# A change to a kernel

A Trainium2 kernel in Tile. Each change is traced through the code before it is run; then its result is given, and at the end why.

## The inputs

From the reference program:

~~~python
kernel_name = 'mk_metaformer_d2_conv_nhwc128_524ca1'
~~~

The reference program's inputs, by name, type and shape:

~~~text
x: float32 [4, 64, 64, 128]
L0_conv_w_qkv: float32 [128, 384]
L0_conv_w_out: float32 [128, 128]
L0_conv_b_out: float32 [128]
L0_ffn_W: float32 [128, 128]
L0_ffn_V: float32 [128, 128]
L0_ffn_gamma: float32 [128]
L0_ffn_beta: float32 [128]
L1_conv_in_proj_w: float32 [512, 128]
L1_conv_conv_w: float32 [256, 1, 3, 3]
L1_conv_conv_b: float32 [256]
L1_conv_x_proj_w: float32 [4, 40, 256]
L1_conv_dt_proj_w: float32 [4, 256, 8]
L1_conv_dt_proj_b: float32 [4, 256]
L1_conv_A_logs: float32 [1024, 16]
L1_conv_Ds: float32 [1024]
L1_conv_norm_g: float32 [256]
L1_conv_norm_b: float32 [256]
L1_conv_out_proj_w: float32 [128, 256]
L1_ffn_gate_w: float32 [64, 128]
L1_ffn_gate_b: float32 [64]
L1_ffn_weight1: float32 [64, 129, 512]
L1_ffn_weight2: float32 [64, 513, 128]
~~~

## The kernel

This version passes the check below. Parts that the changes do not touch are left out, as marked.

~~~python
from contextlib import ExitStack
import concourse.bass as bass
import concourse.tile as tile
from concourse import mybir
from concourse._compat import with_exitstack
from concourse.masks import make_identity
F32 = mybir.dt.float32
AF = mybir.ActivationFunctionType
ALU = mybir.AluOpType
AX = mybir.AxisListType
PSUM = bass.MemoryType.PSUM
DRAM = bass.MemoryType.DRAM
P = 128
B, HW, C = 4, 64, 128
L = HW * HW
CH = 512
NCH = L // CH
RPC = CH // HW
HEADS, DH = 4, 32
D, N, R, K = 256, 16, 8, 4
ND = D // P
NB, BLOCK = 4, 125
DT_ROWS = 0, 96
LP = -(-L // BLOCK) * BLOCK
# ... lines 25 to 29 left out
MOST = 20.0
# ... lines 31 to 40 left out
    mean = ps.tile([P, CH], F32, tag="mm", name="ln_mean")
# ... lines 42 to 48 left out
    var = ps.tile([P, CH], F32, tag="mm", name="ln_var")
# ... lines 50 to 52 left out
    nc.scalar.activation(sd, var, AF.Sqrt, bias=eps)
# ... lines 54 to 56 left out
class Norms:
    def __init__(self, nc, cst, ident, channels, banks=4):
# ... lines 59 to 61 left out
        self.row = cst.tile([P, NCH // 4, P], F32, name="norm_row")
        for a in range(NCH // 4):
            nc.vector.memset(self.mean_at[:, a, a : a + 1], 1.0 / channels)
            for g in range(4):
                rows = slice(32 * g, 32 * g + 32)
                at = 32 * g + a
# ... lines 68 to 71 left out
        return ps.tile([P, CH], F32, tag="norm", name="norm_var", bufs=bufs)
# ... lines 73 to 76 left out
            mean = ps.tile([P, CH], F32, tag="mm", name="norm_mean_ps", bufs=self.banks)
# ... lines 78 to 91 left out
    def end(self, work, var, eps):
        r = work.tile([P, CH], F32, tag="norm_r", name="norm_r")
        self.nc.scalar.activation(r, var, AF.Sqrt, bias=eps)
        self.nc.vector.reciprocal(r, r)
        return r
    def scale(self, ps, r, a, centred):
        nc = self.nc
        step = 4 if self.banks > 3 else 2
        for first in range(0, 4, step):
# ... lines 101 to 103 left out
                each[g] = ps.tile([P, CH], F32, tag="mm", name="norm_each", bufs=self.banks)
# ... lines 105 to 108 left out
def constant(nc, pool, value, name, shape=(P, 1)):
# ... lines 110 to 126 left out
def attention_of_small(ctx, tc, a, x1, flag):
    nc = tc.nc
    cst = ctx.enter_context(tc.tile_pool(name="at_c", bufs=1))
    NJ = L // P
    RING = 8
# ... lines 132 to 134 left out
    ident = cst.tile([P, P], F32, name="ident")
# ... lines 136 to 147 left out
    largest = cst.tile([P, 3, B], F32, name="largest")
# ... lines 149 to 160 left out
    def prepare(b, ln_b, r, big, work, ps):
# ... lines 162 to 164 left out
        sums = work.tile([P, 2, NCH], F32, tag="sums", name="sums")
# ... lines 166 to 181 left out
        norm = work.tile([P, 4, 2], F32, tag="norm", name="norm")
# ... lines 183 to 198 left out
    def attend(stream, work, ps):
        ring = work.tile([P, RING * HEADS, CH], F32, tag="ring", name="ring", bufs=1)
# ... lines 201 to 204 left out
        def scores(tag, size):
# ... lines 206 to 226 left out
            at = 0
# ... lines 228 to 302 left out
        def halves(limit):
            n = 0
            while n < limit and state["halves"] > 0 and ready:
                half = state["half"]
                if n and half == 0 and ready[0][1] == 0:
                    break
                tile = ready[0]
                weighted(half, *tile)
                whole = tile[1] == 0
                if half or whole:
                    ready.pop(0)
                state["half"] = 0 if whole else 1 - half
                state["halves"] -= 4 if whole else 2
                n += 2 if whole else 1
            return n
# ... lines 318 to 320 left out
        turn = 0
# ... lines 322 to 361 left out
    ):
# ... lines 363 to 371 left out
        bound = cst.tile([P, 1], F32, name="bound")
# ... lines 373 to 401 left out
def attention_of_any(ctx, tc, a, x1):
    nc = tc.nc
    cst = ctx.enter_context(tc.tile_pool(name="at_c", bufs=1))
    big = ctx.enter_context(tc.tile_pool(name="at_b", bufs=2))
    work = ctx.enter_context(tc.tile_pool(name="at_w", bufs=2))
    dram = ctx.enter_context(tc.tile_pool(name="at_d", bufs=2, space=DRAM))
    ps = ctx.enter_context(tc.tile_pool(name="at_p", bufs=2, space=PSUM))
    ident = cst.tile([P, P], F32, name="ident")
# ... lines 410 to 417 left out
    NJ = L // P
# ... lines 419 to 425 left out
    def heads(b, p, ln):
# ... lines 427 to 431 left out
        ):
            t = big.tile([P, L], F32, tag=name, name=f"{name}_{b}_{p}")
            sums = work.tile([P, NCH], F32, tag="sums", name="sums")
            for c in range(NCH):
                pt = ps.tile([P, CH], F32, tag="mm", name="qk_ps")
# ... lines 437 to 442 left out
            norm = work.tile([P, 4], F32, tag="norm", name="norm")
# ... lines 444 to 457 left out
            pt = ps.tile([P, 8, 2, DH], F32, tag="mm", name="v_ps")
# ... lines 459 to 468 left out
    def attend(b, p, x, q, k, v):
        part = work.tile([P, 2, NJ, NCH], F32, tag="part", name="part", bufs=1)
# ... lines 471 to 483 left out
        nc.vector.tensor_reduce(top, part, AX.X, ALU.max, negate=True)
        for i in range(2):
            pt = ps.tile([P, CH], F32, tag="mm", name="top_ps")
# ... lines 487 to 530 left out
            pt = ps.tile([P, CH], F32, tag="mm", name="o_ps")
# ... lines 532 to 555 left out
def rnn(ctx, tc, a, x1, x2):
    nc = tc.nc
    cst = ctx.enter_context(tc.tile_pool(name="rn_c", bufs=1))
    ident = cst.tile([P, P], F32, name="ident")
# ... lines 560 to 570 left out
    work = ctx.enter_context(tc.tile_pool(name="rn_w", bufs=2))
# ... lines 572 to 584 left out
    with tc.tile_pool(name="rn_p", bufs=2, space=PSUM) as ps:
        pt = ps.tile([P, CH], F32, tag="one", name="guess_ps", bufs=1)
# ... lines 587 to 589 left out
        for c in range(NCH):
            for b in range(B):
                nc.scalar.activation(
# ... lines 593 to 595 left out
                    bias=guess,
# ... lines 597 to 621 left out
        most = cst.tile([P, 1], F32, name="most")
        nc.vector.reduce_max(most, moved, axis=AX.X)
        pt = ps.tile([P, CH], F32, tag="one", name="most_ps", bufs=1)
        nc.tensor.matmul(pt[0:1, :P], most, ident, start=True, stop=True)
        far = cst.tile([1, 1], F32, name="far")
# ... lines 627 to 631 left out
def rnn_inputs(ctx, tc, a, x1, ident, eps5, z, stats):
    nc = tc.nc
    cst = ctx.enter_context(tc.tile_pool(name="ri_c", bufs=1))
    work = ctx.enter_context(tc.tile_pool(name="ri_w", bufs=2))
    ps = ctx.enter_context(tc.tile_pool(name="ri_p", bufs=2, space=PSUM))
    norms = Norms(nc, cst, ident, C)
    w_ffn = loaded(nc, cst, a["w_ffn"], "w_ffn")
    def centred(b):
        ln = work.tile([P, L], F32, tag="ln", name="ln_o")
        var = norms.begin(ps, 2)
        for n in range(NCH // 4):
            xs = []
            for c in range(4 * n, 4 * n + 4):
                x = work.tile([P, CH], F32, tag="x", name="x_wx", bufs=8)
                nc.sync.dma_start(x, x1[b][:, chunk(c)])
                xs.append([x])
            norms.centre(ps, work, var, n, xs, [[ln[:, chunk(4 * n + g)]] for g in range(4)])
        return ln, norms.end(work, var, eps5)
    ahead = centred(0)
    for b in range(B):
# ... lines 652 to 654 left out
        for c in range(NCH):
            if c % 4 == 0:
                norms.scale(ps, r, c // 4, [[ln[:, chunk(c + g)]] for g in range(4)])
            pt = ps.tile([P, CH], F32, tag="wx", name="wx_ps")
            nc.tensor.matmul(pt, w_ffn, ln[:, chunk(c)], start=True, stop=True)
            nc.scalar.copy(z[:, b, chunk(c)], pt)
            nc.vector.bn_stats(stats[:, b * NCH + c, :], z[:, b, chunk(c)])
def one_by_one(tc, ident, vt, z, y, x1, x2):
# ... lines 663 to 666 left out
    ):
# ... lines 668 to 670 left out
        for c in range(L // steps):
            pt = ps.tile([P, steps, B], F32, tag="step", name="step")
            nc.tensor.matmul(
# ... lines 674 to 678 left out
                skip_group_check=True,
            )
            for s in range(steps):
                t = c * steps + s
                nc.tensor.matmul(
# ... lines 684 to 688 left out
                    skip_group_check=True,
# ... lines 690 to 698 left out
def selective_scan(ctx, tc, a, x2, x3):
# ... lines 700 to 706 left out
    us, ys = stored("u"), stored("y")
# ... lines 708 to 711 left out
    scan_inputs(tc, a, x2, us, gates)
# ... lines 713 to 715 left out
    scans(tc, a, us, ys, flag)
    with tc.If(nc.values_load(flag) > 0):
        scans(tc, a, us, ys, None)
    scan_outputs(tc, a, x2, ys, gates, x3)
@with_exitstack
def scan_inputs(ctx, tc, a, x2, us, gates):
    nc = tc.nc
    cst = ctx.enter_context(tc.tile_pool(name="si_c", bufs=1))
    big = ctx.enter_context(tc.tile_pool(name="si_b", bufs=1))
    work = ctx.enter_context(tc.tile_pool(name="si_w", bufs=2))
    ps = ctx.enter_context(tc.tile_pool(name="si_p", bufs=3, space=PSUM))
    ident = cst.tile([P, P], F32, name="ident")
    make_identity(nc, ident)
    norms = Norms(nc, cst, ident, C, banks=3)
    eps6 = constant(nc, cst, 1e-6, "eps6")
    w_in = loaded(nc, cst, a["w_in"], "w_in")
    w_conv = loaded(nc, cst, a["w_conv"], "w_conv")
    zeros = constant(nc, cst, 0.0, "zeros", (P, LP - L))
# ... lines 734 to 736 left out
    ident32 = cst.tile([P, 32], F32, name="ident32")
    b_conv = cst.tile([P, ND, 4], F32, name="b_conv")
    for i in range(4):
        rows = slice(32 * i, 32 * i + 32)
        nc.vector.tensor_copy(ident32[rows], ident[rows, rows])
        nc.sync.dma_start(b_conv[rows], a["b_conv"].rearrange("(r j) h -> j h r", j=32))
    diag = cst.tile([P, ND, 9, 32], F32, name="diag")
    for h in range(ND):
        for n in range(9):
            nc.vector.tensor_scalar_mul(diag[:, h, n, :], ident32, w_conv[:, h, n : n + 1])
    def centred(b):
        ln = big.tile([P, L], F32, tag="ln", name=f"ln_{b}", bufs=2)
        var = norms.begin(ps, 1)
        for n in range(NCH // 4):
            xs = []
            for c in range(4 * n, 4 * n + 4):
                x = work.tile([P, CH], F32, tag="x", name="x", bufs=6)
                nc.sync.dma_start(x, x2[b][:, chunk(c)])
                xs.append([x])
            yield
            yield
            norms.centre(ps, work, var, n, xs, [[ln[:, chunk(4 * n + g)]] for g in range(4)])
            yield
            yield
        centres[b] = ln, norms.end(work, var, eps6)
    def projected(b):
        ln, r = centres[b]
        xin = xins[b] = big.tile([P, ND, L], F32, tag="xin", name=f"xin_{b}", bufs=2)
        for c in range(NCH):
            if c % 4 == 0:
                norms.scale(ps, r, c // 4, [[ln[:, chunk(c + g)]] for g in range(4)])
            z = work.tile([P, ND, CH], F32, tag="z", name="z")
            for h in range(2 * ND):
                pt = ps.tile([P, CH], F32, tag="mm", name="in_ps")
                nc.tensor.matmul(
                    pt, w_in[:, h * P : (h + 1) * P], ln[:, chunk(c)], start=True, stop=True
# ... lines 773 to 778 left out
            yield
    def convolved(b):
        for h in range(ND):
            u = big.tile([P, L], F32, tag="u", name=f"u_{b}", bufs=2)
            image = xins[b][:, h, :].rearrange("p (h w) -> p h w", w=HW)
            for c0 in range(0, NCH, 4):
                if b == images[-1] and c0:
                    pt = [ps.tile([P, CH], F32, tag="mm", name="conv_ps") for _ in range(3)]
                    pt.append(ps.tile([P, CH], F32, tag="norm", name="conv_ps", bufs=1))
# ... lines 788 to 790 left out
                for n, (dy, dx) in enumerate(taps):
                    left, right = max(0, -dx), min(HW, HW - dx)
                    for i in range(4):
                        first = (c0 + i) * RPC
                        top, end = max(first, -dy), min(first + RPC, HW - dy)
                        for r in range(4):
                            rows = slice(32 * r, 32 * r + 32)
                            to = pt[r][32 * i : 32 * i + 32, :].rearrange("p (h w) -> p h w", w=HW)
                            nc.tensor.matmul(
                                to[:, top - first : end - first, left:right],
                                diag[rows, h, 3 * (dy + 1) + dx + 1, :],
                                image[rows, top + dy : end + dy, left + dx : right + dx],
# ... lines 803 to 805 left out
                for r in range(4):
                    for i in range(4):
                        rows = slice(32 * i, 32 * i + 32)
                        nc.scalar.activation(
# ... lines 810 to 812 left out
                            bias=b_conv[rows, h, r : r + 1],
                        )
                yield
# ... lines 816 to 820 left out
            for o, t in enumerate((u, by_columns)):
                nc.sync.dma_start(us[b][o][:, h, :L], t)
                nc.sync.dma_start(us[b][o][:, h, L:], zeros)
    centres, xins = {}, {}
    images = list(range(B))[::-1]
    for _ in centred(images[0]):
        pass
    for nth in range(-1, B):
        others = [
            step(images[n])
            for step, n in ((projected, nth + 1), (centred, nth + 2))
            if n < B
        ]
        for _ in convolved(images[nth]) if nth >= 0 else range(ND * NCH // 4):
            for _ in range(2):
                for other in others:
                    next(other, None)
        for other in others:
            for _ in other:
                pass
@with_exitstack
def scans(ctx, tc, a, us, ys, flag):
    nc = tc.nc
    cst = ctx.enter_context(tc.tile_pool(name="sc_c", bufs=1))
    work = ctx.enter_context(tc.tile_pool(name="sc_w", bufs=2))
    dram = ctx.enter_context(tc.tile_pool(name="sc_d", bufs=4, space=DRAM))
    ps = ctx.enter_context(tc.tile_pool(name="sc_p", bufs=2, space=PSUM))
    T, W, NS, Q = BLOCK, NB * BLOCK, 4, N // 4
    JB = LP // T
# ... lines 850 to 856 stand in the diff
    C_RING = 8
    SKIP = CH - LANE
# ... lines 859 to 871 stand in the diff
    nc.vector.reduce_sum(one, ident[:, R : R + 1 + DT_ROWS[1] : DT_ROWS[1]], axis=AX.X)
    for h, row in enumerate(DT_ROWS):
        nc.sync.dma_start(w_dt[row : row + R + 1], a["w_dt"][:, :, h * P : (h + 1) * P])
    ds = loaded(nc, cst, a["ds"], "ds")
    na = loaded(nc, cst, a["a_logs"], "a_logs")
    nc.scalar.activation(na, na, AF.Exp)
# ... lines 878 to 886 stand in the diff
    products = cst.tile([P, RINGS[2] * 2 * LANE], F32, name="products")
    slots = {id(ring): n for ring, n in zip((decays, states, products), RINGS)}
    zeros = constant(nc, cst, 0.0, "zeros", (P, P))
    dbs = [ps.tile([P, 2 * CH], F32, tag=f"db{i}", name=f"db{i}", bufs=1) for i in range(2)]
    for db in dbs:
        nc.vector.memset(db[:, SKIP : SKIP + 2 * LANE], 0.0)
        ones = bass.AP(db.tensor, db.offset + SKIP, [db.ap[0], [S, 4 * ND + 1], [1, 1]])
        nc.vector.memset(ones, 1.0)
    if flag is None:
        most = constant(nc, cst, MOST, "most")
# ... lines 897 to 915 stand in the diff
            self.back = k >= 2
            self.blocks = list(range(NB))[:: -1 if self.back else 1]
            begin = JB - 1 if self.back else 0
            self.begins = [i for i in range(NB) if (w * NB + i) % JB == begin]
            self.pieces = []
            for b in range(B):
                first, end = max(w * W, b * LP), min(w * W + W, (b + 1) * LP)
                if first < end:
                    self.pieces.append(
                        (b, slice(first - b * LP, end - b * LP), slice(first - w * W, end - w * W))
                    )
            self.data = slice(0, T) if self.back else slice(2, 2 + T)
            self.into = T + 1 if self.back else 1
            self.at = 1 if self.back else 2
            self.outof = 0 if self.back else T + 1
        def order(self, ap):
            return backwards(ap) if self.back else ap
    STEP = (T - 32) // (NS - 1)
    assert STEP * (NS - 1) + 32 == T <= 32 * NS
    def quartered(of, to, turned):
        for half in range(2) if turned else (None,):
            i = NB if half is None else NB // 2
            yield (
                to if half is None else to[:, :, 2 * half : 2 * half + 2],
                bass.AP(
                    of.tensor,
                    of.offset + (0 if half is None else (2 - 2 * half) * T),
# ... lines 943 to 963 stand in the diff
            xd[64 : 64 + N].rearrange("n (i t) -> n i t", i=NB),
        )
        yield -29
# ... lines 967 to 987 stand in the diff
        yield -21
# ... lines 989 to 1001 stand in the diff
        yield -15
# ... lines 1003 to 1009 stand in the diff
        for turn, i in ((-14, 0), (-13, 2)):
            yield turn
            nc.vector.tensor_mul(
                v.b_diag[:, i : i + 2].rearrange("p s n t -> p (s n) t"),
                b_ps[:, i : i + 2]
                .rearrange("p s (n o) -> p (s n) o", o=1)
                .to_broadcast([P, 2 * N, 32]),
                ident32.rearrange("p (o t) -> p o t", o=1).to_broadcast([P, 2 * N, 32]),
            )
            h = i // 2
# ... lines 1020 to 1038 stand in the diff
            self.start = NB * g + g % 2
            self.tiles = []
        def decay(self, n):
            v = self.v
            at = 4 * self.q + n
            scale = na[:, v.k, self.h, at : at + 1]
            to, dt = window_of(decays, slice(0, P), self, n, v.at, v.dt[:, self.h])
            nc.scalar.activation(to, dt, AF.Exp, scale=scale)
    class Tile:
        def __init__(self, p, pair, nth):
            self.p, self.pair, self.nth = p, pair, nth
            self.v, self.q = pair[0].v, pair[0].q
            self.block = self.v.blocks[nth]
            self.c_at = p % C_RING * 4 * T
        def load(self):
            nc.sync.dma_start(
                c_ring[:, self.c_at : self.c_at + 4 * T],
                self.v.c_rows[self.block, 4 * self.q : 4 * self.q + 4, :]
                .rearrange("(o n) t -> o (n t)", o=1)
                .to_broadcast([P, 4 * T]),
# ... lines 1059 to 1065 stand in the diff
                nc.vector.memset(self.edge(self.db[:, SKIP:], v.into), 0.0)
            for s in range(NS):
                for h in range(ND):
                    first = 32 * ((self.block + 2 * h) % 4)
                    rows = slice(first, first + 32)
                    bank = self.db[:, SKIP + h * LANE :][:, :LANE]
                    to = v.at + STEP * s
                    b = v.b_other if h else v.b_diag
                    nc.tensor.matmul(
                        bank.rearrange("p (n t) -> p n t", n=4)[:, :, to : to + 32],
                        v.dtu[rows, h, s, :],
                        b[rows, s, 4 * self.q : 4 * self.q + 4, :],
# ... lines 1078 to 1087 stand in the diff
        def slot(self, ring, shift=0):
            at = slot_of(ring, self) + shift
            return ring[:, at : at + 2 * LANE]
        def scan(self):
            order = self.v.order
            shift = 1 if self.v.back else 0
            nc.vector.tensor_tensor_scan(
                order(self.slot(states)),
                order(self.slot(decays, shift)),
                order(self.db[:, SKIP + shift :][:, : 2 * LANE]),
# ... lines 1098 to 1101 left out
        def carry(self):
            if self.nth < NB - 1:
                later = self.pair[0].tiles[self.nth + 1]
            elif self.pair[0].g + Q < len(pairs):
                later = pairs[self.pair[0].g + Q][0].tiles[0]
            else:
                return
            if later.block in later.v.begins:
                last = zeros[:, : 4 * ND].rearrange("p (h n) -> p h n", h=ND)
            else:
                last = self.edge(self.slot(states), self.v.outof)
            nc.scalar.copy(self.edge(later.slot(decays), later.v.into), last)
        def times_c(self):
            first = c_ring[:, self.c_at :]
            c = bass.AP(
                c_ring.tensor, first.offset, [first.ap[0], [0, ND], [T, 4], [1, T]]
            )
            h, to = (
                self.slot(ring).rearrange("p (l n t) -> p l n t", n=4, t=S)[
                    :, :, :, self.v.data
                ]
# ... lines 1123 to 1162 stand in the diff
            v = Window(k, w)
            todo.append(v)
            for q in range(Q):
                pair = [Group(v, h, q, len(pairs)) for h in range(ND)]
                pairs.append(pair)
                for nth in range(NB):
                    t = Tile(pair[0].start + 2 * nth, pair, nth)
                    at[t.p] = t
                    for g in pair:
                        g.tiles.append(t)
    BEFORE = 40
    with tc.manual_schedule():
# ... lines 1175 to 1181 stand in the diff
                running.append(v)
            for v in list(running):
                while v.goes_on is not None and p - v.starts >= v.goes_on:
                    v.goes_on = next(v.steps, None)
                if v.goes_on is None:
                    running.remove(v)
        def decay(p):
            for g, which in exponentials.get(p % TILES, ()):
                g += p // TILES * Q
                if g in range(len(pairs)):
                    for n in which:
                        pairs[g][n // 4].decay(n % 4)
# ... lines 1194 to 1201 left out
            13: [(4, (3, 4, 5))],
            14: [(4, (6, 7))],
            15: [(5, (0, 1))],
            0: [(1, (2, 3, 4))],
            1: [(1, (5, 6, 7))],
        }
        def before(p):
            w, turn = divmod(p - 13, TILES)
            if turn or w not in range(len(todo)) or todo[w].k == 3:
                return
# ... lines 1212 to 1231 stand in the diff
        def finished(p):
            w, turn = divmod(p - 25, TILES)
            if turn == 0 and w in range(len(todo)):
                finish(todo[w])
        for p in range(-BEFORE, max(at) + 12):
            finished(p)
            if p + 1 in at:
                at[p + 1].fill()
            if p - 1 in at:
                at[p - 1].carry()
            if p in at:
                at[p].scan()
            sums(p)
            if p in at:
                at[p].times_c()
            if p + 5 in at:
                at[p + 5].load()
            before(p)
            decay(p)
            projections(p)
# ... lines 1252 to 1260 stand in the diff
    nc = tc.nc
    cst = ctx.enter_context(tc.tile_pool(name="so_c", bufs=1))
    work = ctx.enter_context(tc.tile_pool(name="so_w", bufs=2))
    ps = ctx.enter_context(tc.tile_pool(name="so_p", bufs=4, space=PSUM))
    ident = cst.tile([P, P], F32, name="ident")
    make_identity(nc, ident)
    norms = Norms(nc, cst, ident, D)
    eps5 = constant(nc, cst, 1e-5, "eps5")
    norm = loaded(nc, cst, a["norm"], "norm")
    w_out = loaded(nc, cst, a["w_out"], "w_out")
    def centred(b):
        by_columns = work.tile([P, ND, L], F32, tag="yc", name=f"yc_{b}", bufs=1)
        nc.sync.dma_start(by_columns, ys[b][1][:, :, :L])
        other = by_columns.rearrange("p d (w h) -> p d h w", w=HW)
        t = work.tile([P, ND, L], F32, tag="t", name=f"ln_y_{b}")
        var = norms.begin(ps, 2)
        for n in range(NCH // 4):
            yn = []
            for c in range(4 * n, 4 * n + 4):
                y = work.tile([P, ND, CH], F32, tag="y", name="y", bufs=5)
                nc.sync.dma_start(y, ys[b][0][:, :, chunk(c)])
                for h in range(ND):
                    rows = y[:, h].rearrange("p (h w) -> p h w", w=HW)
                    nc.vector.tensor_add(rows, rows, other[:, h, c * RPC : (c + 1) * RPC, :])
                yn.append([y[:, h] for h in range(ND)])
# ... lines 1286 to 1293 left out
        return t, norms.end(work, var, eps5)
    ahead = centred(0)
    for b in range(B):
# ... lines 1297 to 1299 left out
        for c in range(NCH):
            t = ln[:, :, chunk(c)]
            if c % 4 == 0:
                norms.scale(
# ... lines 1304 to 1307 left out
            for h in range(ND):
                nc.scalar.activation(
                    t[:, h, :],
                    t[:, h, :],
                    AF.Identity,
                    scale=norm[:, 0, h : h + 1],
                    bias=norm[:, 1, h : h + 1],
# ... lines 1315 to 1317 left out
            for h in range(ND):
                nc.tensor.matmul(
                    pt, w_out[:, h, :], t[:, h, :], start=h == 0, stop=h == ND - 1
# ... lines 1321 to 1326 left out
def experts(ctx, tc, a, x3, out):
    nc = tc.nc
    cst = ctx.enter_context(tc.tile_pool(name="ex_c", bufs=1))
    big = ctx.enter_context(tc.tile_pool(name="ex_b", bufs=1))
    work = ctx.enter_context(tc.tile_pool(name="ex_w", bufs=2))
    ps = ctx.enter_context(tc.tile_pool(name="ex_p", bufs=4, space=PSUM))
    dram = ctx.enter_context(tc.tile_pool(name="ex_d", bufs=1, space=DRAM))
    ident = cst.tile([P, P], F32, name="ident")
    make_identity(nc, ident)
    norms = Norms(nc, cst, ident, C)
# ... lines 1337 to 1346 left out
    for pair in range(B // 2):
        lns = []
        logits = passing.tile([P, L], F32, tag="logits", name="logits")
        for i in range(2):
            b = 2 * pair + i
            x = big.tile([P, L], F32, tag=f"x{b}", name=f"x_{b}")
            nc.sync.dma_start(x, x3[b])
            xs.append(x)
            ln = passing.tile([P, L], F32, tag=f"ln{i}", name=f"ln_{b}")
            lns.append(ln)
# ... lines 1357 to 1362 left out
            r = norms.end(work, var, eps5)
            rows = slice(E * i, E * i + E)
            for c in range(NCH):
                if c % 4 == 0:
                    norms.scale(ps, r, c // 4, views[c // 2 + 1])
                pt = ps.tile([P, CH], F32, tag="mm", name="gate_ps")
# ... lines 1369 to 1371 left out
        nc.vector.tensor_reduce(t[:, 0:1], logits, AX.X, ALU.max, negate=True)
        nc.scalar.activation(logits, logits, AF.Exp, bias=t[:, 0:1], accum_out=t[:, 1:2])
# ... lines 1374 to 1377 left out
        kept = big.tile([P, L], F32, tag=f"kept{pair}", name=f"kept_{pair}")
        nc.vector.match_replace(kept, top, logits, 0.0)
        nc.vector.tensor_sub(kept, logits, kept)
        chosen.append(kept)
        accs = [ps.tile([P, E], F32, tag="acc", name="pool_ps", bufs=2) for _ in range(2)]
        for g in range(L // CH):
# ... lines 1384 to 1388 left out
            for i in range(2):
                pl = ps.tile([P, 4, P], F32, tag="mm", name="ln_t_ps")
# ... lines 1391 to 1393 left out
                nc.scalar.copy(sl, pl)
# ... lines 1395 to 1403 left out
        for i in range(2):
            nc.vector.tensor_copy(pooled[:, :, 2 * pair + i], accs[i])
    G, AHEAD = 4, 6
# ... lines 1407 to 1422 left out
    outs = cst.tile([P, SETS, C], F32, name="outs")
    hidden = {}
    def first_layer(s):
        pt = ps.tile([P, HID], F32, tag="mm", name="h_ps")
# ... lines 1427 to 1437 left out
    def turned(s, h):
        pt = ps.tile([P, NHC, G, 32], F32, tag="mm", name="h_t_ps")
        for n in range(NHC):
            nc.tensor.transpose(
                pt[:, n].rearrange("p g b -> p (g b)"), h[:, n : HID : NHC], ident
            )
        t = work.tile([P, NHC, G, 32], F32, tag="hidden", name="hidden", bufs=3)
        bias = b1[:, :, G * s : G * s + G].rearrange("p n (g o) -> p n g o", o=1)
        nc.vector.tensor_add(t, pt, bias.to_broadcast([P, NHC, G, 32]))
        nc.scalar.activation(t, t, AF.Gelu)
        hidden[s] = t
    def second_layer(s):
        pt = ps.tile([P, C], F32, tag="mw", name="e_ps", bufs=1)
# ... lines 1451 to 1460 left out
        nc.scalar.copy(outs[:, s, :], pt)
    hs = {}
    for s in range(SETS + 2):
# ... lines 1464 to 1467 left out
        if 0 <= s - 1 < SETS:
            turned(s - 1, hs.pop(s - 1))
        if 0 <= s - 2 < SETS:
            second_layer(s - 2)
    turned_outs = dram.tile([P, SETS, C], F32, name="turned_outs")
    nc.sync.dma_start(turned_outs, outs)
    by_expert = []
    for pair in range(B // 2):
        t = work.tile([P, C], F32, tag="by_expert", name="by_expert")
        for i in range(2):
            for g in range(G):
                row = 32 * g + 2 * pair + i
                nc.sync.dma_start(t[E * i + g : E * i + E : G, :], turned_outs[row])
        nc.vector.tensor_add(t, t, b2)
        by_expert.append(t)
    for pair in range(B // 2):
        for c in range(NCH):
            pos = []
            for i in range(2):
                rows = slice(E * i, E * i + E)
                po = ps.tile([P, CH], F32, tag="mm", name="scatter_ps")
                nc.tensor.matmul(
                    po, by_expert[pair][rows], chosen[pair][rows, chunk(c)], start=True, stop=True
                )
                pos.append(po)
            for i in range(2):
                b = 2 * pair + i
# ... lines 1495 to 1508 left out
def laid_out(i):
    import numpy as np
    def heads_of(w):
        w = w.reshape(C, 2, 2, DH)
        return np.concatenate([w, np.zeros_like(w)], axis=3).reshape(C, 2, P)
    def each_head(w):
        pair = heads_of(w)
        out = np.zeros((C, 2, 2, P), w.dtype)
        out[:, :, 0, : P // 2] = pair[:, :, : P // 2]
        out[:, :, 1, P // 2 :] = pair[:, :, P // 2 :]
        return out
    def apart(w):
        out = np.zeros((K, P, D), w.dtype)
        out[:, 32 : 32 + N], out[:, 64 : 64 + N] = w[:, R : R + N], w[:, R + N :]
# ... lines 1523 to 1530 stand in the diff
    gate_b = i["L1_ffn_gate_b"]
    arrays = {
        "x": i["x"].reshape(B * L, C).T,
        "wq": qkv[:, :C],
        "wk": qkv[:, C : 2 * C],
        "wv": qkv[:, 2 * C :],
        "wo": i["L0_conv_w_out"],
        "wq_each": each_head(qkv[:, :C]),
        "wk_pairs": heads_of(qkv[:, C : 2 * C]),
        "wo_pairs": i["L0_conv_w_out"].reshape(2, 2 * DH, C).transpose(1, 0, 2),
        "bo": i["L0_conv_b_out"].reshape(C, 1),
# ... lines 1542 to 1548 stand in the diff
        "w_dt": np.concatenate(
            [i["L1_conv_dt_proj_w"].transpose(2, 0, 1), i["L1_conv_dt_proj_b"][None]], axis=0
# ... lines 1551 to 1560 stand in the diff
        "w2": w2[:, :HID, :].reshape(E, P, NHC * C).transpose(1, 0, 2),
        "b1": w1[:, C, :].reshape(E, P, NHC).transpose(1, 2, 0),
        "b2": np.concatenate([w2[:, HID, :], w2[:, HID, :]], axis=0),
    }
    return {k: np.ascontiguousarray(v) for k, v in arrays.items()}
def kernel(**inputs):
    import numpy as np
    import concourse.bacc as bacc
    from concourse.bass_utils import run_bass_kernel_spmd
    arrays = laid_out({k: np.asarray(v) for k, v in inputs.items()})
    nc = bacc.Bacc("TRN2", target_bir_lowering=False, num_devices=1)
    a = {
        k: nc.dram_tensor(f"in_{k}", v.shape, F32, kind="ExternalInput").ap()
        for k, v in arrays.items()
    }
    out = nc.dram_tensor("out", (C, B * L), F32, kind="ExternalOutput").ap()
# ... lines 1577 to 1580 left out
    return np.ascontiguousarray(got.T).reshape(B, HW, HW, C)
~~~

## The check

Each version is built for the chip and then run in the instruction-level simulator with its race detector on. The run must end, and the outputs must be finite and agree with the reference within bounds. A version can fail by a data race, a semaphore race, a deadlock, NaN or inf, wrong values, a read of memory that it has not written, or a refusal by the build. The simulator fills memory that was never written with NaN and refuses most reads of bytes that still belong to an earlier tile. Tile gives a tile its slot at its first write; tiles of one tag take their slots in the order in which the code first writes them, while other ready work may be reordered; a deadlock over slots is found when the kernel is built.

## Change 1, to the kernel above

~~~diff
--- before.py
+++ after.py
@@ -850,7 +850,7 @@
     NW = B * JB // NB
     assert NW * NB == B * JB
     TILES = Q * NB
-    HALF = P // 2
+    HALF, WH = P // 2, W // 2
     S = T + 2
     LANE = 4 * S
     RINGS = 12, 4, 12
@@ -859,13 +859,9 @@
     ident = cst.tile([P, P], F32, name="ident")
     make_identity(nc, ident)
     ident32 = cst.tile([P, 32], F32, name="ident32")
-    fold = cst.tile([P, HALF], F32, name="fold")
     for i in range(4):
         rows = slice(32 * i, 32 * i + 32)
         nc.vector.tensor_copy(ident32[rows], ident[rows, rows])
-    for i in range(2):
-        rows = slice(HALF * i, HALF * i + HALF)
-        nc.vector.tensor_copy(fold[rows], ident[rows, rows])
     w_x = loaded(nc, cst, a["w_x"], "w_x")
     w_dt = cst.tile([P, K, P], F32, name="w_dt")
     one = cst.tile([P, 1], F32, name="one")
@@ -878,9 +874,9 @@
     nc.vector.tensor_scalar_mul(na, na, -1.0)
     skip = cst.tile([P, ND], F32, name="skip")
     nc.vector.reduce_sum(skip, ds.rearrange("p k h -> p h k"), axis=AX.X)
-    skips = cst.tile([P, ND, HALF], F32, name="skips")
+    skips = cst.tile([P, ND, 32], F32, name="skips")
     for h in range(ND):
-        nc.vector.tensor_scalar_mul(skips[:, h], fold, skip[:, h : h + 1])
+        nc.vector.tensor_scalar_mul(skips[:, h], ident32, skip[:, h : h + 1])
     decays = cst.tile([P, RINGS[0] * 2 * LANE + 1], F32, name="decays")
     nc.vector.memset(decays, 0.0)
     states = cst.tile([P, RINGS[1] * 2 * LANE], F32, name="states")
@@ -897,19 +893,26 @@
     else:
         largest = cst.tile([P, K * NW], F32, name="largest")
     c_ring = cst.tile([P, C_RING * 4 * T], F32, name="c_ring")
-    mm = ps.tile([P, ND, CH], F32, tag="mm", name="mm", bufs=1)
+    ym = ps.tile([P, 4, CH], F32, tag="ym", name="ym", bufs=1)
+    nc.vector.memset(ym, 0.0)
+    y, mm = ym[:, :, :WH], ym[:, :, CH // 2 :]
+    wide = mm[:, :, :WH]
+    def cleared(of):
+        nc.scalar.copy(of, zeros[:, 0:1].rearrange("p (r o) -> p r o", o=1).to_broadcast(list(of.shape)))
     def slot_of(ring, t):
         n = slots[id(ring)]
         if n % (3 * NB) == 0:
             return (t.pair[0].g % (n // NB) * NB + t.nth) * 2 * LANE
         return t.p % n * 2 * LANE
-    def window_of(ring, rows, g, n, at, other):
-        places = [slot_of(ring, g.tiles[g.v.blocks.index(i)]) + g.h * LANE for i in range(NB)]
+    def window_of(ring, rows, g, n, at, other, blocks=range(NB)):
+        places = [slot_of(ring, g.tiles[g.v.blocks.index(i)]) + g.h * LANE for i in blocks]
         first = ring[rows, places[0] + n * S + at :]
         of = bass.AP(
-            ring.tensor, first.offset, [first.ap[0], [places[1] - places[0], NB], [1, T]]
+            ring.tensor,
+            first.offset,
+            [first.ap[0], [places[1] - places[0], len(places)], [1, T]],
         )
-        return of, other.rearrange("p (i t) -> p i t", i=NB)
+        return of, other.rearrange("p (i t) -> p i t", t=T)
     class Window:
         def __init__(self, k, w):
             self.k = k
@@ -943,21 +946,31 @@
                     [of.ap[0], [STEP, NS], [T, i], [1, 32]],
                 ),
             )
+    def halves(of, h):
+        return of[:, h].rearrange("p (j t) -> p j t", j=2)
     def project(v):
         k = v.k
         yield -BEFORE
         v.u = work.tile([P, ND, W], F32, tag="u", name="u")
         for b, of, to in v.pieces:
             nc.sync.dma_start(v.u[:, :, to], us[b][k % 2][:, :, of])
-        x_ps = mm[:, 0]
         for h, turn in enumerate((-33, -31)):
             yield turn
-            nc.tensor.matmul(
-                x_ps[:, :W], w_x[:, h, k, :], v.u[:, h, :], start=h == 0, stop=h == ND - 1
-            )
+            for j in range(2):
+                nc.tensor.matmul(
+                    wide[:, 2 + j],
+                    w_x[:, h, k, :],
+                    v.u[:, h, j * WH : (j + 1) * WH],
+                    start=False,
+                    stop=h == ND - 1,
+                    skip_group_check=True,
+                )
         yield -30
         xd = work.tile([P, W], F32, tag="xd", name="xd", bufs=1)
-        nc.scalar.activation(xd, x_ps[:, :W], AF.Identity, bias=one)
+        nc.scalar.activation(
+            xd.rearrange("p (j t) -> p j t", j=2), wide[:, 2:], AF.Identity, bias=one
+        )
+        cleared(wide[:, 2:])
         v.c_rows = dram.tile([NB, N, T], F32, tag="c", name="c_rows")
         nc.sync.dma_start(
             v.c_rows.rearrange("i n t -> n i t"),
@@ -967,21 +980,29 @@
         b_rows = work.tile([32 + N, NS, NB, 32], F32, tag="b_rows", name="b_rows", bufs=1)
         for to, of in quartered(xd[32 : 32 + N], b_rows[32:], False):
             nc.scalar.copy(to, of)
-        yield -23
-        pts = mm[:, :, :W]
-        for h, row in enumerate(DT_ROWS):
-            rows = slice(row, row + R + 1)
-            nc.tensor.matmul(pts[:, h], w_dt[rows, k, :], xd[rows], start=True, stop=True)
+        yield -24.5
+        for j in range(2):
+            for h, row in enumerate(DT_ROWS):
+                rows = slice(row, row + R + 1)
+                nc.tensor.matmul(
+                    wide[:, 2 * h + j],
+                    w_dt[rows, k, :],
+                    xd[rows, j * WH : (j + 1) * WH],
+                    start=False,
+                    stop=True,
+                    skip_group_check=True,
+                )
         yield -22
         e = work.tile([P, ND, W], F32, tag="e", name="e", bufs=1)
+        parts = e.rearrange("p h (j t) -> p (h j) t", j=2)
         if v is todo[0]:
             nc.scalar.preload_act_table_set("natural_log_exp_and_others")
         if flag is None:
-            nc.scalar.activation(e, pts, AF.Relu, scale=-1.0, bias=most)
+            nc.scalar.activation(parts, wide, AF.Relu, scale=-1.0, bias=most)
             nc.scalar.activation(e, e, AF.Exp, scale=-1.0, bias=most)
         else:
             nth = todo.index(v)
-            nc.scalar.activation(e, pts, AF.Exp, accum_out=largest[:, nth : nth + 1])
+            nc.scalar.activation(parts, wide, AF.Exp, accum_out=largest[:, nth : nth + 1])
         low = work.tile([P, ND * NS * P], F32, tag="low", name="low", bufs=1)
         bound = low[:, : ND * W].rearrange("p (h t) -> p h t", h=ND)
         nc.scalar.activation(bound, e, AF.Copy, scale=-0.5, bias=1.0)
@@ -989,13 +1010,15 @@
         nc.gpsimd.tensor_mul(bound, bound, e)
         if flag is None:
             for h in range(ND):
-                nc.vector.tensor_max(bound[:, h], pts[:, h], bound[:, h])
-        nc.scalar.activation(pts, e, AF.Ln, bias=1.0)
+                nc.vector.tensor_max(halves(bound, h), wide[:, 2 * h : 2 * h + 2], halves(bound, h))
+        nc.scalar.activation(wide, parts, AF.Ln, bias=1.0)
         yield -19
         v.dt = work.tile([P, ND, W], F32, tag="dt", name="dt")
         for h, turn in enumerate((-19, -18)):
             yield turn
-            nc.vector.tensor_max(v.dt[:, h], pts[:, h], bound[:, h])
+            nc.vector.tensor_max(
+                halves(v.dt, h), wide[:, 2 * h : 2 * h + 2], halves(bound, h)
+            )
         yield -17
         dtu = work.tile([P, ND, W], F32, tag="e", name="dtu", bufs=1)
         nc.gpsimd.tensor_mul(dtu, v.dt, v.u)
@@ -1003,7 +1026,14 @@
         b_ps = mm[:, 1, : NS * N].rearrange("p (s n) -> p s n", s=NS)
         for i in range(NS):
             part = b_rows[32 : 32 + N, i].rearrange("n i t -> n (i t)")
-            nc.tensor.transpose(b_ps[:, i, :], part, ident[32 : 32 + N, 32 : 32 + N])
+            nc.tensor.matmul(
+                b_ps[:, i, :],
+                part,
+                ident[32 : 32 + N, 32 : 32 + N],
+                start=False,
+                stop=True,
+                skip_group_check=True,
+            )
         yield -14
         v.b_diag = work.tile([P, NS, N, 32], F32, tag="b_diag", name="b_diag")
         quarters = work.tile([P, ND, NS, NB, 32], F32, tag="low", name="quarters", bufs=1)
@@ -1020,19 +1050,29 @@
             for to, of in quartered(dtu[:, h], quarters[:, h], h):
                 nc.scalar.copy(to, of)
         yield -12
+        cleared(mm[:, 1:2, : NS * N])
         v.b_other = work.tile([P, NS, N, 32], F32, tag="b_other", name="b_other")
         for r in range(2):
             to, of = (slice(HALF * x, HALF * x + HALF) for x in (r, 1 - r))
             nc.sync.dma_start(v.b_other[to], v.b_diag[of])
         yield -11
         v.dtu = work.tile([P, ND, NS, P], F32, tag="dtu_t", name="dtu_t")
-        turned = mm.rearrange("p h (s d) -> p h s d", s=NS)
         for h in range(ND):
             for i in range(NS):
                 part = quarters[:, h, i].rearrange("p i t -> p (i t)")
-                nc.tensor.transpose(turned[:, h, i, :], part, ident)
+                at = i % 2 * P
+                nc.tensor.matmul(
+                    mm[:, 2 * h + i // 2, at : at + P],
+                    part,
+                    ident,
+                    start=False,
+                    stop=True,
+                    skip_group_check=True,
+                )
         yield -10
-        nc.scalar.copy(v.dtu, turned)
+        nc.scalar.copy(v.dtu.rearrange("p h (j s) d -> p (h j) (s d)", j=2), mm)
+        yield -9
+        cleared(mm)
     class Group:
         def __init__(self, v, h, q, g):
             self.v, self.h, self.q, self.g = v, h, q, g
@@ -1059,7 +1099,6 @@
             )
         def fill(self):
             self.db = dbs[self.p % 2]
-            y = summed[-1]
             idle = 2 if self.block % 2 else 1
             v = self.v
             if self.p - 2 in at and at[self.p - 2].v.back != v.back:
@@ -1078,10 +1117,15 @@
                         start=True,
                         stop=True,
                     )
-                if y is not None:
+                if summed[-1]:
                     rows = slice(32 * idle, 32 * idle + 32)
                     nc.tensor.matmul(
-                        y[:, idle // 2, :P], zeros[rows], zeros[rows], start=False, stop=False
+                        y[:, idle, :P],
+                        zeros[rows],
+                        zeros[rows],
+                        start=False,
+                        stop=False,
+                        skip_group_check=True,
                     )
         def edge(self, of, at):
             return of[:, : 2 * LANE].rearrange("p (h n t) -> p h n t", h=ND, t=S)[:, :, :, at]
@@ -1123,40 +1167,64 @@
                 for ring in (states, products)
             )
             nc.gpsimd.tensor_mul(to, h, c)
-    summed = [None]
+    summed = [False]
+    def to_y(r, h, j):
+        c = 32 * (2 * h + j)
+        return y[c : c + 32, r, :]
+    def each_tile():
+        for r in range(4):
+            for h in range(ND):
+                for j in range(2):
+                    yield r, h, j
     def sum_of(pair, n):
         v, q = pair[0].v, pair[0].q
         if q == 0 and n == 0:
-            v.y = ps.tile([P, 2, CH], F32, tag="y", name="y", bufs=1)
-            summed.append(v.y)
-        for r in range(2):
-            rows = slice(HALF * r, HALF * r + HALF)
-            for h, g in enumerate(pair):
-                y = v.y[HALF * h : HALF * h + HALF, r, :W]
-                begins = q == 0 and n == 0
-                ends = q == Q - 1 and n == 3
-                of, to = window_of(products, rows, g, n, v.data.start, y)
-                nc.tensor.matmul(to, ident[rows, rows], of, start=begins, stop=ends)
+            summed.append(True)
+        for r, h, j in each_tile():
+            rows = slice(32 * r, 32 * r + 32)
+            of, to = window_of(
+                products, rows, pair[h], n, v.data.start, to_y(r, h, j), (2 * j, 2 * j + 1)
+            )
+            nc.tensor.matmul(
+                to,
+                ident32[rows],
+                of,
+                start=q == 0 and n == 0,
+                stop=q == Q - 1 and n == 3,
+                skip_group_check=True,
+            )
         if n == 3:
-            summed.append(v.y if q < Q - 1 else None)
+            summed.append(q < Q - 1)
     def add_other(v):
         if v.k == 3:
             return
-        for r in range(2):
-            rows = slice(HALF * r, HALF * r + HALF)
-            for h in range(ND):
-                nc.tensor.matmul(
-                    v.y[HALF * h : HALF * h + HALF, r, :W],
-                    skips[rows, h, :] if v.back else ident[rows, rows],
-                    v.other[rows, h, :],
-                    start=False,
-                    stop=False,
-                )
+        for r, h, j in each_tile():
+            rows = slice(32 * r, 32 * r + 32)
+            nc.tensor.matmul(
+                to_y(r, h, j),
+                skips[rows, h, :] if v.back else ident32[rows],
+                v.other[rows, h, j * WH : (j + 1) * WH],
+                start=False,
+                stop=False,
+                skip_group_check=True,
+            )
     def finish(v):
-        v.sum = work.tile([P, ND, W], F32, tag="sum", name="sum", bufs=1)
-        nc.scalar.copy(v.sum, v.y[:, :, :W])
+        v.sum = work.tile([P, 4, WH], F32, tag="sum", name="sum", bufs=1)
+        nc.scalar.copy(v.sum, y)
         for b, of, to in v.pieces:
-            nc.sync.dma_start(ys[b][v.k % 2][:, :, of], v.sum[:, :, to])
+            for j in range(2):
+                first, end = max(to.start, j * WH), min(to.stop, (j + 1) * WH)
+                if first >= end:
+                    continue
+                at = of.start + first - to.start
+                for h in range(ND):
+                    c = 32 * (2 * h + j)
+                    nc.sync.dma_start(
+                        ys[b][v.k % 2][:, h, at : at + end - first].rearrange(
+                            "(r c) t -> c r t", r=4
+                        ),
+                        v.sum[c : c + 32, :, first - j * WH : end - j * WH],
+                    )
     todo, pairs, at = [], [], {}
     for k in (2, 3, 0, 1):
         for w in list(range(NW))[:: -1 if k >= 2 else 1]:
@@ -1175,7 +1243,7 @@
         running = []
         def projections(p):
             nth, turn = divmod(p + BEFORE, TILES)
-            if turn == 0 and nth < len(todo):
+            if turn == 0 and nth in range(len(todo)):
                 v = todo[nth]
                 v.steps, v.starts = project(v), nth * TILES
                 v.goes_on = next(v.steps)
@@ -1212,20 +1280,15 @@
             v = todo[w]
             v.other = work.tile([P, ND, W], F32, tag="sum", name="other", bufs=1)
             for b, of, to in v.pieces:
-                if v.back:
-                    nc.sync.dma_start(v.other[:, :, to], us[b][v.k % 2][:, :, of])
-                    continue
-                for h in range(ND):
-                    for r in range(2):
-                        nc.sync.dma_start(
-                            v.other[HALF * r : HALF * r + HALF, h, to],
-                            ys[b][v.k % 2][HALF * h : HALF * h + HALF, r, of],
-                        )
+                of_all = us if v.back else ys
+                nc.sync.dma_start(v.other[:, :, to], of_all[b][v.k % 2][:, :, of])
         def sums(p):
             g, turn = divmod(p - 10, NB)
-            for g, n in ((g, 0), (g, 1)) if turn == 0 else ((g, 2), (g, 3)) if turn == 2 else ():
-                if g in range(len(pairs)):
-                    sum_of(pairs[g], n)
+            if turn % 2 == 0 and g in range(len(pairs)):
+                sum_of(pairs[g], turn)
+            projections(p - 0.5)
+            if turn % 2 == 0 and g in range(len(pairs)):
+                sum_of(pairs[g], turn + 1)
             w, turn = divmod(p - 23, TILES)
             if turn == 0 and w in range(len(todo)):
                 add_other(todo[w])
@@ -1252,9 +1315,9 @@
     if flag is not None:
         high = cst.tile([P, 1], F32, name="high")
         nc.vector.reduce_max(high, largest, axis=AX.X)
-        nc.tensor.matmul(mm[0:1, 0, :P], high, ident, start=True, stop=True)
+        nc.tensor.matmul(ym[0:1, 0, :P], high, ident, start=True, stop=True)
         far = cst.tile([1, 1], F32, name="far")
-        nc.vector.reduce_max(far, mm[0:1, 0, :P], axis=AX.X)
+        nc.vector.reduce_max(far, ym[0:1, 0, :P], axis=AX.X)
         nc.vector.tensor_scalar(flag, far, MOST_EXP, None, ALU.is_gt)
 @with_exitstack
 def scan_outputs(ctx, tc, a, x2, ys, gates, x3):
@@ -1523,8 +1586,6 @@
         for row in DT_ROWS:
             out[:, row : row + R] = w[:, :R]
         return out
-    def turned(w):
-        return w.reshape(*w.shape[:-1], 2, 2, P // 2).swapaxes(-3, -2).reshape(*w.shape)
     qkv = i["L0_conv_w_qkv"]
     ip, cw = i["L1_conv_in_proj_w"], i["L1_conv_conv_w"]
     w1, w2 = i["L1_ffn_weight1"], i["L1_ffn_weight2"]
@@ -1542,7 +1603,7 @@
         "w_ffn": i["L0_ffn_W"].T,
         "v_ffn": i["L0_ffn_V"].T,
         "bn": np.stack([i["L0_ffn_gamma"], i["L0_ffn_beta"]], axis=1),
-        "w_in": np.concatenate([ip[:D].T, turned(ip[D:].T)], axis=1),
+        "w_in": ip.T,
         "w_conv": cw.reshape(ND, P, 9).transpose(1, 0, 2),
         "b_conv": i["L1_conv_conv_b"].reshape(ND, P).T,
         "w_x": apart(i["L1_conv_x_proj_w"]).reshape(K, P, ND, P).transpose(3, 2, 0, 1),
@@ -1551,10 +1612,10 @@
         ),
         "a_logs": i["L1_conv_A_logs"].reshape(K, ND, P, N).transpose(2, 0, 1, 3),
         "ds": i["L1_conv_Ds"].reshape(K, ND, P).transpose(2, 0, 1),
-        "norm": turned(np.stack([i["L1_conv_norm_g"], i["L1_conv_norm_b"]]))
+        "norm": np.stack([i["L1_conv_norm_g"], i["L1_conv_norm_b"]])
         .reshape(2, ND, P)
         .transpose(2, 0, 1),
-        "w_out": turned(i["L1_conv_out_proj_w"]).reshape(C, ND, P).transpose(2, 1, 0),
+        "w_out": i["L1_conv_out_proj_w"].reshape(C, ND, P).transpose(2, 1, 0),
         "w_gate": i["L1_ffn_gate_w"].T,
         "b_gate": np.concatenate([gate_b, gate_b]).reshape(P, 1),
         "w1": w1[:, :C, :].transpose(1, 0, 2),
~~~

### Trace

1. The hunks in order.
   - `HALF, WH`: WH = 250. `fold` goes and `skips` becomes [P, ND, 32] from `ident32`.
   - One PSUM tile `ym` [P, 4, 512] (4 banks) replaces `mm` and the rotating `y`. It is memset to 0 and split into `y` (columns 0-249), `mm` (256-511) and `wide` (256-505). `cleared` writes zeros by ScalarE.
   - `window_of` takes `blocks`.
   - `project`: x, dt, B and dtu products go into `mm` with `start=False`. The dt turn moves to -24.5, and clears are added.
   - `fill`: the dummy matmul goes to bank `idle`.
   - `sum_of`, `add_other`, `finish`: 32-row tiles, bank r, quadrant 2h+j. `finish` stores by pieces.
   - `projections`/`before`/`sums`: bound check, one DMA per piece, `projections(p - 0.5)` between two sums.
   - The flag reduction uses `ym`. `laid_out` drops `turned`.

2. Space in PSUM. `ym` takes 4 banks and `dbs` is two tiles of 2 banks, so 8 of 8, the same total as before (mm 2, y 2, dbs 4). It fits. In SBUF `fold` goes and `skips` shrinks.

3. Channel layout. `to_y(r, h, j)` has channels 32r..32r+31 of half h, columns 250j.. of the window, in bank r, partitions 32(2h+j). `finish` stores `v.sum[c : c + 32, :, ...]` to rows "(r c)" as c, r, t, so channel 32r+c receives bank r. Shapes [32, 4, len] agree. `w_in`, `norm` and `w_out` all lose `turned`, so the natural order is consistent, and `add_other` reads `v.other` in that order. Closed.

4. Row tiles in one bank. The Trainium skill's PSUM page says that different row tiles may not write one bank at the same time. Sums use rows 32r on bank r, and the dummy uses rows 32·idle on bank idle. The dt product uses row tile 0 on banks 0, 1 and row tile 3 on banks 2, 3. It is issued between `sum_of(.., turn)` (ending with row tile 3 on bank 3) and the next sum (beginning with row tile 0 on bank 0). Before row tile 1 reaches bank 1, row tile 0 has four later matmuls of its own to start. `b_ps` uses rows 32-47 on bank 1, the same row tile as r = 1. No conflict is shown by these lines. ScalarE or VectorE against TensorE in a bank of `ym` is ordered by Tile, since it is one tensor.

5. Turns. `project` of window n runs a step at p = 16n + turn. x: -33 and -31, read and cleared at -30. dt: -24.5 (called in `sums` at p = 16n-24). Ln written into `wide` at -21. Read at -19 and -18. `b_ps` at -15, read at -14 and -13, cleared at -12. dtu at -11, read at -10, `cleared(mm)` at -9. Sums of window w with `start=True` (q == 0, n == 0) run at p = 16w+10.

6. Question: does a `start=True` of y break the two-part x sum? By the PSUM page it clears the written bits of the whole bank in each written quadrant, data kept. The x parts run at p ≡ 15 and 1 (mod 16) and the start at p ≡ 10. It does not fall between them. The x clear comes at p ≡ 2 and dt writes at 7.5, after `cleared(mm)` at 7. dt is accumulated on zeros or overwrites; both are right. Closed.

7. Question: what lies under the next products after Ln? `nc.scalar.activation(wide, parts, AF.Ln, bias=1.0)` fills all four `wide` regions with softplus values. After the reads at -19 and -18 come `yield -17`, the `dtu` multiply on GpSimd, `yield -15` and then `b_ps`. No `cleared` stands there. ScalarE writes do not change the written bits, so whether a following `start=False` matmul adds or overwrites depends on the last TensorE action on those columns.

8. A middle window, n = 2: dt at p = 7.5 sets the bits of columns 256-505 in all banks. At p = 10 `sums` runs before `projections(p)`, and window 0's first sum has `start=True` in all four banks and all four quadrants (r, h, j cover 16 tiles). The bits are clear. Ln is then written at p = 11. Window 3's x at p = 15 into banks 2, 3 overwrites, then h = 1 adds at p = 17. `b_ps` at p = 17 overwrites bank 1. It is cleared to zero at p = 20; dtu at p = 21 adds on zero or overwrites. All right, so the steady state is saved by the sum of window n-2.

9. The first windows, n = 0 and 1, have no window n-2. Window 0: dt at p = -24.5 sets the bits of columns 256-505. `sums(-24)` through `sums(9)` give g < 0, because `divmod(p - 10, NB)` is negative, so no `start=True` reaches `ym` before p = 10. `fill`'s `start=True` matmuls go to `db` banks only. Its dummy is held off by `summed = [False]`. Ln is written at p = -21, with the bits still set.

10. Window 1's x at p = -17: `wide[:, 2 + j]`, `start=False`, bits set, data = window 0's softplus for h = 1. The matmul adds. `xd` of window 1 becomes x + dt(window 0) + one, for B, C and dt rows alike. Window 0's `b_ps` at p = -15: `mm[:, 1, :64]` lies in `wide[:, 1]` (h = 0, j = 1), bits set, so B becomes B + softplus. Window 0's dtu at p = -11: bank 0 columns 256-505 still hold Ln, and the transposed dtu is added to it. Banks 2, 3 were cleared at p = -14 after window 1's x read, and the first 64 `mm` columns of bank 1 at p = -12, but bank 0 and the rest of bank 1 were not.

11. Does anything hide it? The old transposes and dt/x matmuls overwrote through `start=True` or transpose mode; those are now plain `start=False` matmuls. The initial memset of `ym` covers only the first use. Window 1's own dt follows `cleared(mm)` at p = -9, -8.5, so it multiplies a wrong `xd` cleanly. Its Ln at p = -5 also has no start before `b_ps` at p = 1 and dtu at p = 5, and window 2's x at p = -1 and 1 adds onto window 1's softplus. So windows 0, 1 and 2 of direction k = 2 are computed from wrong operands, and the state carried on starts wrong.

12. Other ends: the values are all finite (softplus plus products). The memory was written, so it is no unwritten read. The accesses are ordered within one tile. The final `ym[0:1, 0, :P]` matmul has `start=True`. `-24.5` compares as a plain number with `p - v.starts`, and `projections(p - 0.5)` never gives turn 0, so no window starts twice.

13. Weighing: the build, space, row tiles and layout close. The fault of steps 9 to 11 is certain on every schedule, as it follows from program order on TensorE and from the bits. It would show as finite outputs that differ for part of one image. The one doubt is whether the bounds notice a few wrong windows; additions of dt to dtu itself are not small. The forecast is wrong values.

Verdict before the run: it gives wrong values (chance of passing: 14 in 100).

### Result

The version failed with a data race.

~~~text
PsumBankConflict: PSUM bank conflict (core 0): PE WRITE(ym_57338) and the earlier PE WRITE(ym_57338) both use PSUM bank 6, partitions 0-31, and nothing orders them: the earlier instruction is PE instruction #16268 and engine PE is only synchronized with PE instructions through #16256. PSUM collision: two Tensor Engine matmuls from different row tiles (stationary operands at SBUF partitions 64 and 96, tiling mode 32x128) write the same PSUM bank quadrant (partitions 0-127 and 0-127) without ordering. The PE array runs different row tiles of one tiling mode concurrently; on trn2 this is NRT error 1004 (PSUM_COLLISION) at 4 or more fp32 columns per matmul and silently wrong sums at 1-2 columns.
Prior Instruction I-58157 :  PE Matmult out=[dt.float32@ym_57338_set+1024:[[2048, 128], [1, 128]]] in=[dt.float32@zeros_57328_set+8192:[[128, 32], [1, 128]], dt.float32@zeros_57328_set+8192:[[128, 32], [1, 128]]] start_tensor_calc=False stop_tensor_calc=False tile_size=(32, 128) tile_position=(64, 0) 
Current Instruction I-58177 :  PE Matmult out=[dt.float32@ym_57338_set+1280:[[2048, 128], [1, 250]]] in=[dt.float32@xd_57951_set+48000:[[500, 9], [1, 250]], dt.float32@w_dt_57308_set+49408:[[512, 9], [1, 128]]] start_tensor_calc=False stop_tensor_calc=True tile_size=(32, 128) tile_position=(96, 0) 
~~~

## Trying a fix

The prior matmul is the dummy of `fill`: rows 64-95, `idle` 2, offset 1024 is bank 2 column 0. The current one is dt, h = 1, j = 0: row 96 of `DT_ROWS`, offset 1280 is bank 2 column 256. Both run in mode 32x128, with only matmuls between them. PE's known order ends at #16256, before dummy #16268, so step 4 dismissed this pair wrongly. Moving dt and y into one tile set it off. With `idle` 1 the dummy on rows 32-63 and bank 1 meets dt's row 0 on bank 1 likewise. Dummies need an idle row tile that agrees with dt on its bank: tile 0 on bank 0 for odd blocks, tile 3 on bank 3 for even ones. Separately, steps 9 to 11 hold: `wide` must be cleared after its last read.

~~~diff
--- before.py
+++ after.py
@@ -1020,4 +1020,5 @@
                 halves(v.dt, h), wide[:, 2 * h : 2 * h + 2], halves(bound, h)
             )
+        cleared(wide)
         yield -17
         dtu = work.tile([P, ND, W], F32, tag="e", name="dtu", bufs=1)
@@ -1100,5 +1101,5 @@
         def fill(self):
             self.db = dbs[self.p % 2]
-            idle = 2 if self.block % 2 else 1
+            idle = 0 if self.block % 2 else 3
             v = self.v
             if self.p - 2 in at and at[self.p - 2].v.back != v.back:
~~~

Odd blocks use row tiles 1 and 3 and even ones 0 and 2, so tiles 0 and 3 are still idle. dt writes bank 0 from tile 0 and bank 3 from tile 3, as the dummies now do; B products keep bank 1 alone among 32x128 matmuls. The new clear precedes the next window's x at turn -33. No space is added. The risk is the sums on banks 1 and 2: they share banks with dt from other row tiles, though their 32-column outputs suggest another tiling mode. Chance of passing: 72 in 100.

The patched version passed the check.

The run confirms that the new dummy tiles remove the reported conflict; it was not run on a chip. The patch cures that pair and keeps the dt turn and row tiles. "B products keep bank 1 alone" is false: dt with h = 0, j = 1 writes bank 1 too. No run tested `cleared(wide)` alone; the need for it rests on the order of the code and the written-bits rule, as traced in steps 9 to 11. dt's order against the sums on banks 1 and 2 is unchanged.

## Why change 1 failed

Deciding rule (PSUM page of the Trainium skill, and the message): different row tiles of one tiling mode must not write one bank quadrant unordered; queue order is not enough. Before the change `y` and `mm` were separate PSUM tiles, so dummies and dt never shared a bank.

On a chip such overlap raises 1004 (PSUM page; widths 128 and 250). Sixteen `sum_of` matmuls stand between; whether the pair overlaps was not run.

The trace in hindsight. Step 4 went wrong. It lists "the dummy uses rows 32·idle on bank idle" and "row tile 3 on banks 2, 3", then compares dt only with the sums, so the pair of dummy and dt was never formed. The arithmetic was on the page.

"Row tile 0 has four later matmuls" argues from issue spacing, which the PSUM page does not accept between row tiles. Step 12's "ordered within one tile" falls for the same reason: two TensorE writes got queue order only. Step 13's claim that the row tiles close repeats the error of step 4.

Steps 9 to 11 foresee sums onto leftover softplus in windows 0 to 2. The failing run stopped at the bank conflict, and the patched version passed with a clear added there, so no run shown bears out the forecast of visible wrong values. Whether the bounds would notice those windows without the clear is not shown.

To carry over. When separate PSUM tiles are merged into shared banks, list the row tile, tiling mode and bank of every matmul into them, zero-adding dummies included, and compare each pair that only PE queue order separates.
